# A change to a kernel

A Trainium2 kernel in raw Bass. Each change is traced through the code before it is run; then its result is given, and at the end why.

## The inputs

The reference program's inputs, by name, type and shape:

~~~text
x: float32 [12500, 16]
src: int32 [412500]
dst: int32 [412500]
edge_attr_16: float32 [412500, 16]
edge_type_8: int32 [412500]
edge_type_90: int32 [412500]
L0_gnn_Ws: float32 [16, 16]
L0_gnn_Wa: float32 [1, 48]
L0_gnn_weight: float32 [30, 16, 16]
L0_gnn_w_comp: float32 [90, 30]
L1_gnn_edge_emb: float32 [8, 256]
L1_gnn_w_ih: float32 [48, 16]
L1_gnn_w_hh: float32 [48, 16]
L1_gnn_b_ih: float32 [48]
L1_gnn_b_hh: float32 [48]
~~~

## The kernel

This version passes the check below. Parts that the changes do not touch are left out, as marked.

~~~python
import concourse.bass as bass
from concourse import mybir
from contextlib import ExitStack
F32 = mybir.dt.float32
I32 = mybir.dt.int32
BF16 = mybir.dt.bfloat16
F16 = mybir.dt.float16
ALU = mybir.AluOpType
ACT = mybir.ActivationFunctionType
AX = mybir.AxisListType.X
P = 128
D = 16
EPS = 1e-5
CHUNK = 62
QUAD, DUO = 4, 2
QUADS = 5
class Layer:
    def __init__(self, n, by_act, known, edge_types, kinds, strips, mats, outs, rows):
        self.n, self.by_act, self.known, self.edge_types, self.kinds = n, by_act, known, edge_types, kinds
# ... lines 20 to 22 left out
        self.own = CHUNK - self.share
# ... lines 24 to 27 left out
    def done(self, m, q, duo):
        return m * self.duos + (self.starts[q] // DUO + duo + 1)
def build(nc, x, src, dst, edge_attr, type_8, type_90, Ws, Wa, weight, w_comp,
# ... lines 31 to 34 left out
    CHUNKS = -(-EDGES // (P * CHUNK))
    CHUNKS += CHUNKS % 2
    COLS = CHUNKS * CHUNK
# ... lines 38 to 42 left out
    GROUP = 7
    GROUPS = TILES // GROUP
    REST = 112
    RD = D + 1
# ... lines 47 to 58 left out
    BLOCKS = 8
# ... lines 60 to 63 left out
    STRIP = 32
# ... lines 65 to 69 left out
    with ctx:
# ... lines 71 to 74 left out
        def sem(name):
            return ctx.enter_context(nc.semaphore(name))
        def sems(name):
            return [sem(f"{name}_{h}") for h in range(2)]
# ... lines 79 to 91 left out
        known = t8_sb[:, 0:CHUNKS * DUO * D].bitcast(F32).rearrange("p (c f) -> p c f", f=D)
        dst_sb = sb("dst_sb", [P, COLS + 1], I32)
        dst_before = sb("dst_before", [P, 1], I32)
        whole = sb("whole", [P, COLS])
# ... lines 96 to 98 left out
        earlier = sb("earlier", [P, P])
# ... lines 100 to 114 left out
        emb_sb = sb("emb_sb", [3 * STRIP, D * D])
        type_mats = sb("type_mats", [3 * STRIP, D * D], BF16)
# ... lines 117 to 123 left out
        hot_key = sb("hot_key", [P, 2, BLOCKS, QUAD * P], BF16)
# ... lines 125 to 130 left out
        by_in = sb("by_in", [P, DUO, RD, D])
# ... lines 132 to 178 left out
        val = sb("val", [P, GROUP, D])
# ... lines 180 to 182 left out
        catT = sb("catT", [2 * D + 2, GROUP * P])
        t1_buf = t0_buf[:, :, 0:GROUP * TYPES * D]
        gates = sb("gates", [P, GROUP, 2 * D])
        cand = sb("cand", [P, GROUP, D])
        out_buf = sb("out_buf", [P, 2, GROUP, D])
        ps_table = [ps(f"ps_table_{h}", [P, BANKS, 512]) for h in range(2)]
        ps_misc = ps("ps_misc", [P, 512])
        ps_hist = ps("ps_hist", [P, 512])
        def gate_view(h):
            return ps_table[h][:, 0, 0:GROUP * 4 * D].rearrange("p (t g) -> p t g", g=4 * D)
        pads_set = sem("pads_set")
        consts_set = sem("consts_set")
        weights_in, x_in, edges_in, late_in = sem("weights_in"), sem("x_in"), sem("edges_in"), sem("late_in")
        wab_set, mats_ps, mats_sb, mats_out = sem("wab_set"), sem("mats_ps"), sem("mats_sb"), sem("mats_out")
        rel_in, scores_ps = sem("rel_in"), sem("scores_ps")
        prep = sem("prep")
        flags_set, flags_ps = sem("flags_set"), sem("flags_ps")
        x_parts_set, x_tile_set, rel_parts_set = sem("x_parts_set"), sem("x_tile_set"), sem("rel_parts_set")
        stack_in = sem("stack_in")
        order_set, order_ps, order_flag = sem("order_set"), sem("order_ps"), sem("order_flag")
        xT_ps, xT_sb, t0_ps = sem("xT_ps"), sem("xT_sb"), sem("t0_ps")
        t0_sb = sem("t0_sb")
        t0_out = [sem(f"t0_out_{k}") for k in range(4)]
        idx0_set, rows0_in, rows0_used = sems("idx0_set"), sems("rows0_in"), sems("rows0_used")
        he_in, he_used = sems("he_in"), sems("he_used")
        chunk_step = sem("chunk_step")
        scan0_set, scan0_out = sems("scan0_set"), sems("scan0_out")
        hot_set, hot_used, hist_ps = sems("hot_set"), sems("hot_used"), sem("hist_ps")
        node_step, offset_ps, rows_ps = sem("node_step"), sem("offset_ps"), sem("rows_ps")
        carry_step = sem("carry_step")
        ends_ps, carry_ps, carry_set, fixed = sem("ends_ps"), sem("carry_ps"), sem("carry_set"), sem("fixed")
        gather_begun = sem("gather_begun")
        group0_set, sums0_in, sums0_used = sems("group0_set"), sems("sums0_in"), sem("sums0_used")
        ln_step = sem("ln_step")
        var_set, std_set, y_set = sem("var_set"), sem("std_set"), sem("y_set")
        state_set = sem("state_set")
        yT_ps, yT_sb, t1_ps, t1_sb, t1_out = sem("yT_ps"), sem("yT_sb"), sem("t1_ps"), sem("t1_sb"), sems("t1_out")
        idx1_set, rows1_in, cont_set = sems("idx1_set"), sems("rows1_in"), sem("cont_set")
        scan1_set, scan1_out = sems("scan1_set"), sems("scan1_out")
# ... lines 222 to 227 stand in the diff
        known_in, types_pad_set, types_in = sem("known_in"), sem("types_pad_set"), sem("types_in")
        match_rest = sem("match_rest")
        products_ps, products_used, rows_made = sems("products_ps"), sems("products_used"), sems("rows_made")
        edge_in, edge_step, spread_set = sem("edge_in"), sem("edge_step"), sem("spread_set")
        summed, sums_sb, sums_out = sem("summed"), sem("sums_sb"), sem("sums_out")
        out_set, out_out = sems("out_set"), sems("out_out")
        block = ctx.enter_context(nc.Block())
        def wait_past(eng, signal, value):
            if not (isinstance(value, int) and value <= 0):
                eng.wait_ge(signal, value)
        def col(n):
            return bass.ds(n * CHUNK, CHUNK)
        def tiles(g):
            return bass.ds(g * GROUP, GROUP)
# ... lines 242 to 262 left out
        WEIGHTS_IN, X_IN, EDGES_IN, LATE_IN, HE_IN = 4 * 16, 2 * 16, 10 * 16, 14 * 16, 3 * 16
        SUMS_IN = 16 * GROUP
        layers = [
# ... lines 266 to 270 left out
        def _(sp):
# ... lines 272 to 299 left out
            with nc.allow_non_contiguous_dma(reason="small weights, transposed once"):
                for k in range(3):
                    sp.dma_start(emb_sb[k * STRIP:k * STRIP + TYPES, :], edge_emb).then_inc(late_in, 16)
                sp.dma_start(type_w[:, :, :], edge_emb.rearrange("t (m h) -> h t m", h=D)).then_inc(late_in, 16)
                for w, row, own in ((w_ih, 0, 2 * D), (w_hh, D, 3 * D)):
                    sp.dma_start(gate_w[row:row + D, 0:2 * D], w[0:2 * D, :].rearrange("g i -> i g")
                                 ).then_inc(late_in, 16)
                    sp.dma_start(gate_w[row:row + D, own:own + D], w[2 * D:3 * D, :].rearrange("g i -> i g")
                                 ).then_inc(late_in, 16)
                for b, row, own in ((b_ih, 2 * D, 2 * D), (b_hh, 2 * D + 1, 3 * D)):
                    b = b.rearrange("(a g) -> a g", a=1)
                    sp.dma_start(gate_w[row:row + 1, 0:2 * D], b[:, 0:2 * D]).then_inc(late_in, 16)
                    sp.dma_start(gate_w[row:row + 1, own:own + D], b[:, 2 * D:3 * D]).then_inc(late_in, 16)
                sp.dma_start(scan0[ROWS:ROWS + 1, :], zero_row[:, :]).then_inc(late_in, 16)
                sp.dma_start(scan1[ROWS:ROWS + 1, :], zero_row[:, 0:D]).then_inc(late_in, 16)
# ... lines 315 to 317 left out
            def pair(i):
                for h in range(2):
                    wait_past(sp, he_used[h], i)
                    load_he(i * 2 + h, h)
                    sp.dma_start(he[P - 1:P, h, :, :], he_last[:, col(i * 2 + h), :]).then_inc(he_in[h], 16)
# ... lines 323 to 348 left out
            sp.dma_start(t8_sb[0:REST, 0:COLS], body[0:REST, :]).then_inc(types_in, 16)
            sp.dma_start(t8_sb[REST:P - 1, 0:COLS], body[REST:P - 1, :]).then_inc(types_in, 16)
            sp.dma_start(t8_sb[P - 1:P, 0:LAST], last).then_inc(types_in, 16)
            sum_edges(0, scan0, 2 * D)
            def pair(i):
                for h in range(2):
                    sp.wait_ge(t1_sb, i * 2 + h + 1)
                    sp.dma_start(table1_v[:, tiles(i * 2 + h), :],
                                 t1_buf[:, h, :].rearrange("p (t f) -> p t f", t=GROUP)).then_inc(t1_out[h], 16)
# ... lines 358 to 361 left out
            def pair(i):
                for h in range(2):
                    sp.wait_ge(out_set[h], i + 1)
                    sp.dma_start(out_v[:, tiles(i * 2 + h), :], out_buf[:, h, :, :]).then_inc(out_out[h], 16)
# ... lines 366 to 368 left out
            sp.wait_ge(out_set[0], GROUPS // 2)
            sp.dma_start(out_v[:, tiles(GROUPS - 2), :], out_buf[:, 0, :, :]).then_inc(out_out[0], 16)
            sp.wait_ge(out_set[1], GROUPS // 2)
            sp.dma_start(out_v[:, TILES - GROUP:TILES - 1, :], out_buf[:, 1, 0:GROUP - 1, :]).then_inc(out_out[1], 16)
            sp.dma_start(out[(TILES - 1) * P:NODES, :], out_buf[0:TAIL, 1, GROUP - 1, :]).then_inc(out_out[1], 16)
            sp.wait_ge(out_out[0], 16 * (GROUPS // 2))
            sp.wait_ge(out_out[1], 16 * (GROUPS // 2 + 1))
        @block.gpsimd
        def _(pool):
# ... lines 378 to 412 left out
            def pair(i):
                for h in range(2):
                    pool.wait_ge(idx0_set[h], i + 1)
                    wait_past(pool, rows0_used[h], i)
                    for k in range(4):
                        pool.wait_ge(t0_out[k], 16 * (TILES // 4 + (k >= 2)))
                    gather(rows0[:, h, :, :], table0, idx[:, h, :], layers[0].own, rows0_in[h])
# ... lines 420 to 423 left out
            pool.wait_ge(late_in, LATE_IN)
            def pair(i):
                for h in range(2):
                    pool.wait_ge(group0_set[h], i + 1)
                    wait_past(pool, sums0_used, i * 2 + (h - 1))
                    pool.wait_ge(fixed, 16)
                    gather(sums0[:, h, :, :], scan0, group_row[:, h, :], GROUP, sums0_in[h])
# ... lines 431 to 433 left out
            def pair(i):
                for h in range(2):
                    pool.wait_ge(idx1_set[h], i + 1)
                    wait_past(pool, scan1_set[h], i)
                    for half in range(2):
                        pool.wait_ge(t1_out[half], 16 * (GROUPS // 2))
                    gather(rows1[:, h, :, :], table1, idx[:, h, :], layers[1].own, rows1_in[h])
# ... lines 441 to 444 left out
            def pair(i):
                for h in range(2):
                    pool.wait_ge(group1_set[h], i + 1)
                    wait_past(pool, m_set, i * 2 + (h - 1))
                    pool.wait_ge(fixed, 32)
                    gather(sums1[:, h, :, :], scan1, group_row[:, h, :], GROUP, sums1_in[h])
# ... lines 451 to 454 left out
        def _(pe):
            pe.wait_ge(weights_in, WEIGHTS_IN)
            pe.matmul(ps_misc[0:RELS, 0:D * D], wcT[:, :], basis[:, :], start=True, stop=True).then_inc(mats_ps, 1)
# ... lines 458 to 470 left out
            def pair(i):
                for h in range(2):
                    wait_past(pe, xT_sb, i * 2 + h)
                    transpose_x(i * 2 + h + 1, 1 - h)
                    pe.wait_ge(xT_sb, i * 2 + h + 1)
                    wait_past(pe, t0_sb, i * 2 + (h - 1))
                    for b in range(BANKS):
                        last = pe.matmul(ps_table[h][:, b, 0:BW], xT[:, h, :], rel_stack[:, b * BW:(b + 1) * BW],
                                         start=True, stop=True)
                    last.then_inc(t0_ps, 1)
# ... lines 481 to 488 left out
            for k in range(2):
                last = pe.matmul(ps_misc[0:2 * D, k * P:(k + 1) * P], flag_cols[:, k, :], ident[:, :],
                                 start=True, stop=True)
            last.then_inc(flags_ps, 1)
            pe.matmul(ps_hist[0:TILES, 0:P], zeros_bf[:, 0:TILES], zeros_bf[:, :], start=True, stop=False)
            def count_edges(i, q):
                pe.wait_ge(hot_set[q % 2], i * HOTS + q // 2 + 1)
                for k in range(min(HOT, CHUNK - q % HOTS * HOT)):
                    last = pe.matmul(ps_hist[0:TILES, 0:P], hot_hi[:, q % 2, k // 2, :, k % 2],
# ... lines 498 to 500 left out
            def spread_quad(lay, m, parity, q):
                pe.wait_ge(keys_set[lay.n], m + 1)
                wait_past(pe, match_sb[lay.n], m * QUADS + q)
                for k in range(int(q < lay.known), 2):
                    for c in range(lay.widths[q]):
                        at = lay.starts[q] + c
                        last = pe.transpose(match_bank[:, k, c * P:(c + 1) * P],
                                            match_cols[:, parity, k, at:at + 1].to_broadcast([P, P]), ident_f16[:, :])
                last.then_inc(match_ps[lay.n], 1)
            def products(lay, m, parity, q, duo):
                quad = m * QUADS + q
                pe.wait_ge(match_set[lay.n], quad + 1)
                if lay.by_act < BLOCKS:
# ... lines 514 to 519 stand in the diff
                    wait_past(pe, products_used[lay.n], lay.done(*before, duo))
                    b = lay.half(parity, q)
                    for t, edges in columns:
                        for g in range(BLOCKS):
                            width = len(range(g, TILES, BLOCKS)) * D
                            for part in range(3):
                                pe.matmul(ps_table[duo][:, 0, t * BLOCK_W:t * BLOCK_W + width], hot_key[:, b, g, edges],
# ... lines 527 to 531 left out
                before = (m, q - 1) if q > 0 and duo * DUO < lay.widths[q - 1] else (m - 1, QUADS - 1)
                wait_past(pe, products_used[lay.n], lay.done(*before, duo))
# ... lines 534 to 538 left out
            def chunk_by_products(lay, m, parity, last, between=lambda q: None):
                for q in range(QUADS):
                    if lay.known <= q < QUADS - 1:
                        spread_quad(lay, m, parity, q + 1)
# ... lines 543 to 552 left out
            def pair(i, last=False):
                for h in range(2):
                    def counts(q):
                        for k in COUNT_WITH[q]:
                            count_edges(i, h * HOTS + k)
                    if last and h == 1:
                        for k in range(HOTS):
                            count_edges(i, h * HOTS + k)
                    else:
                        chunk_by_products(layers[0], i * 2 + (h + 1), (h + 1) % 2, last, counts)
# ... lines 563 to 568 left out
            def carries(layer, width):
                pe.wait_ge(carry_step, 1 + 3 * layer)
                pe.transpose(ps_misc[0:width, 0:P], last_state[:, 0:width], ident[:, :]).then_inc(ends_ps, 1)
                pe.wait_ge(carry_step, 3 + 3 * layer)
                pe.transpose(ps_misc[:, P:P + width], carryT[0:width, :], ident[0:width, 0:width]).then_inc(carry_ps, 1)
            carries(0, 2 * D)
            pe.wait_ge(node_step, 2)
            pe.matmul(ps_misc[0:TILES, 2 * P:2 * P + 1], earlier[0:TILES, 0:TILES], node_end[:, P - 1:P],
                      start=True, stop=True).then_inc(offset_ps, 1)
            pe.wait_ge(node_step, 6)
            pe.transpose(ps_misc[:, 3 * P:3 * P + TILES], node_end[:, :], ident[0:TILES, 0:TILES]).then_inc(rows_ps, 1)
            def sum_edges(layer, width):
                def add(c):
                    pe.wait_ge(spread_set, c + (layer * COLS + 1))
                    for b, bank in enumerate(sum_banks):
                        cols = SUM_TILES * width
                        last = pe.matmul(bank[:, 0:cols], edge_lo[:, :], whole[:, b * cols:(b + 1) * cols],
                                         start=isinstance(c, int) and c == 0, stop=isinstance(c, int) and c == COLS - 1)
                    last.then_inc(summed, 1)
                with out_of_order(pe):
                    add(0)
                    with pe.Fori(1, COLS - 1) as c:
# ... lines 591 to 596 stand in the diff
                    last = pe.transpose(bank[0:hi - lo, (k % 4) * P:(k % 4 + 1) * P],
                                        cat[:, h, k, lo:hi], ident[:, :])
                return last
            pe.wait_ge(late_in, LATE_IN)
            def pair(i):
                for h in range(2):
                    pe.wait_ge(y_set, i * 2 + h + 1)
                    turn(h, D, 2 * D).then_inc(yT_ps, 1)
                    pe.wait_ge(yT_sb, i * 2 + h + 1)
                    wait_past(pe, t1_sb, i * 2 + h)
                    for k in range(GROUP):
                        last = pe.matmul(ps_table[h][:, k // 4, (k % 4) * P:(k % 4 + 1) * P],
                                         catT[0:D, k * P:(k + 1) * P], type_cols, start=True, stop=True)
                    last.then_inc(t1_ps, 1)
# ... lines 611 to 618 stand in the diff
                    if not (last and h == 1):
                        chunk_by_products(layers[1], i * 2 + (h + 1), (h + 1) % 2, last)
            pair(0)
            with pe.Fori(1, PAIRS - 1) as i:
# ... lines 623 to 626 left out
            def pair(i):
                for h in range(2):
                    pe.wait_ge(m_set, i * 2 + h + 1)
                    turn(h, 0, 2 * D).then_inc(mT_ps, 1)
                    pe.wait_ge(mT_sb, i * 2 + h + 1)
                    wait_past(pe, pre_set, i * 2 + h)
                    for k in range(GROUP):
                        last = pe.matmul(ps_table[h][:, 0, k * 4 * D:(k + 1) * 4 * D],
                                         catT[:, k * P:(k + 1) * P], gate_w[:, :], start=True, stop=True)
                    last.then_inc(gates_ps, 1)
            pair(0)
            with pe.Fori(1, GROUPS // 2) as i:
                pair(i)
        @block.scalar
        def _(act):
# ... lines 642 to 654 left out
            act.copy(xT[:, 0, :], xT_bank[0]).then_inc(xT_sb, 1)
            def table_tile(t, h, k, stored):
                act.wait_ge(xT_ps, t + 2)
                act.copy(xT[:, 1 - h, :], xT_bank[1 - h]).then_inc(xT_sb, 1)
                act.wait_ge(t0_ps, t + 1)
                wait_past(act, t0_out[k], stored * 16)
                act.copy(t0_tiles[k].rearrange("p (b c) -> p b c", b=BANKS), ps_table[h][:, :, 0:BW]).then_inc(t0_sb, 1)
# ... lines 662 to 669 left out
            def one_hot(lay, m, parity, q):
                quad = m * QUADS + q
                own = slice(0, lay.strips)
                act.wait_ge(match_ps[lay.n], quad + 1)
                if q < lay.known:
                    wait_past(act, products_ps[lay.n], lay.done(m - 1, q, 0))
                    types, last_block = hot_known[:, :], 0
                else:
                    before = (m, q - 2) if q - 2 >= lay.known else (m - 1, q - 2 + QUADS - lay.known)
                    wait_past(act, products_ps[lay.n], lay.done(*before, 1))
                    b = lay.half(parity, q)
                    types, last_block = hot_type[own, b, :], lay.by_act
                    for g in range(BLOCKS):
                        act.activation(hot_key[:, b, g, :], match_bank[:, 0, :], ACT.Abs, bias=less_key[:, g:g + 1])
                act.activation(types, match_bank[own, 1, 0:lay.widths[q] * P], ACT.Abs, bias=less_type[own, lay.n:lay.n + 1]
                               ).then_inc(match_sb[lay.n], 1)
                act.wait_ge(match_sb[lay.n], quad + 1)
                if last_block:
                    last = act.activation(hot_key[:, b, 0:last_block, :], hot_key[:, b, 0:last_block, :], ACT.Relu,
                                          bias=ones[:, 0:1], scale=-1.0)
                if lay.by_act == BLOCKS:
                    last = act.activation(types, types, ACT.Relu, bias=ones[own, 0:1], scale=-1.0)
# ... lines 692 to 698 stand in the diff
                def pair(i, last=False):
                    for h in range(2):
                        m = i * 2 + (h + 1)
                        if not (last and h == 1):
                            for q in range(ahead, QUADS):
                                one_hot(lay, m, 1 - h, q)
                        if not last:
                            for q in range(ahead):
                                one_hot(lay, m + 1, h, q)
                        act.wait_ge(scan_set[h], i + 1)
                        act.dma_start(stored[:, col(i * 2 + h), :], scanned[:, h, :, 0:stored.shape[2]]
                                      ).then_inc(scan_out[h], 16)
                pair(0)
                with act.Fori(1, PAIRS - 1) as i:
# ... lines 713 to 718 stand in the diff
                    act.activation(std[:, :], stat[:, 3, :], ACT.Sqrt).then_inc(std_set, 1)
                    act.wait_ge(y_set, i * 2 + h + 1)
                    act.copy(state[:, tiles(i * 2 + h), :], cat[:, h, :, D:2 * D]).then_inc(state_set, 1)
                    act.wait_ge(yT_ps, i * 2 + h + 1)
                    act.copy(catT[0:D, 0:4 * P], ps_misc[0:D, :])
                    act.copy(catT[0:D, 4 * P:GROUP * P], ps_hist[0:D, 0:(GROUP - 4) * P]).then_inc(yT_sb, 1)
                    act.wait_ge(t1_ps, i * 2 + h + 1)
                    wait_past(act, t1_out[h], i * 16)
                    act.copy(t1_buf[:, h, 0:4 * P], ps_table[h][:, 0, :])
                    act.copy(t1_buf[:, h, 4 * P:GROUP * P], ps_table[h][:, 1, 0:(GROUP - 4) * P]).then_inc(t1_sb, 1)
            pair(0)
# ... lines 730 to 749 stand in the diff
            def step(ins):
                prep_n[0] += 1
                ins.then_inc(prep, 1)
                dve.wait_ge(prep, prep_n[0])
            dve.memset(x_sb[:, TILES - 1, :], 0.0)
            dve.memset(node_parts[:, :, TILES:TILES + 2, :], 0.0)
            dve.memset(emb_sb[:, :], 0.0)
# ... lines 757 to 768 left out
            dve.memset(catT[2 * D:2 * D + 2, :], 1.0)
            dve.memset(node_row[:, TILES:TILES + 2 * GROUP], 0)
            dve.memset(pass_on[:, 0:1], 0.0)
            dve.memset(endsT[:, :], 0.0).then_inc(pads_set, 1)
            def split(value, rest, parts):
                step(dve.tensor_copy(parts[0], value))
                step(dve.tensor_tensor(rest, value, parts[0], ALU.subtract))
                step(dve.tensor_copy(parts[1], rest))
                return dve.tensor_tensor(parts[2], rest, parts[1], ALU.subtract)
# ... lines 778 to 785 left out
            dve.tensor_copy(mats[:, :], ps_misc[0:RELS, 0:D * D]).then_inc(mats_sb, 1)
# ... lines 787 to 813 left out
            def index(lay, n, h, done):
                edges = bass.ds(n * CHUNK, lay.own)
                dve.scalar_tensor_tensor(out=idx[:, h, 0:lay.own], in0=src_sb[:, edges], scalar=float(lay.kinds),
                                         in1=lay.edge_types[:, edges], op0=ALU.mult, op1=ALU.add).then_inc(done[h], 1)
# ... lines 818 to 820 left out
            def pair(i):
                for h in range(2):
                    dve.wait_ge(xT_ps, i * 2 + h + 1)
                    stack_tile(i * 2 + h + 2, h)
# ... lines 825 to 828 left out
            split(rel_rows[:, :, :].rearrange("r i o -> r o i"),
                  whole[0:RELS, 0:RD * D].rearrange("r (o i) -> r o i", i=D),
                  [rel_mats[:, k, :, :] for k in range(3)]).then_inc(product_mats_set[0], 1)
            dve.wait_ge(product_mats_set[0], 1)
# ... lines 833 to 867 left out
            def keys(lay, m, parity, base):
                edges = bass.ds(m * CHUNK + lay.own, lay.share)
                own = slice(0, lay.share)
                dve.tensor_scalar(match_i[:, 0, own], src_sb[:, edges], BLOCKS * P - 1, None, ALU.bitwise_and)
                dve.tensor_scalar(match_i[:, 1, own], src_sb[:, edges], (BLOCKS * P).bit_length() - 1, None,
                                  ALU.logical_shift_right).then_inc(match_step[lay.n], 1)
                dve.wait_ge(match_step[lay.n], base + 1)
                wait_past(dve, match_ps[lay.n], (m - 1) * QUADS)
                dve.tensor_copy(match_cols[:, parity, 0, own], match_i[:, 0, own])
                dve.tensor_copy(match_cols[:, parity, 1, own], lay.edge_types[:, edges])
                dve.tensor_tensor(hot_tile[:, parity, own, :],
                                  match_i[:, 1, own].unsqueeze(2).to_broadcast([P, lay.share, BLOCK_TILES]),
                                  iota_i[:, 0:BLOCK_TILES].unsqueeze(1).to_broadcast([P, lay.share, BLOCK_TILES]),
                                  ALU.is_equal).then_inc(keys_set[lay.n], 1)
            def make_rows(lay, m, half, q, base, between):
                for duo in range(lay.widths[q] // DUO):
                    own = lay.starts[q] + duo * DUO
                    if duo == 1:
                        between(q)
                    def done(k):
                        dve.wait_ge(match_step[lay.n], base + (2 * duo + k))
                    dve.wait_ge(products_ps[lay.n], lay.done(m, q, duo))
# ... lines 890 to 901 left out
                    wait_past(dve, rows_made[lay.n], m * lay.duos + own // DUO)
# ... lines 903 to 906 left out
                    dve.wait_ge(products_used[lay.n], lay.done(m, q, duo))
                    dve.tensor_reduce(lay.rows[:, half, lay.own + own:lay.own + own + DUO, 0:lay.outs],
                                      by_in[:, :, 0:lay.outs, :], AX, ALU.add).then_inc(rows_made[lay.n], 1)
            def rest_one_hot(lay, quad, b):
                if lay.by_act < BLOCKS:
                    dve.wait_ge(match_sb[lay.n], quad + 1)
                    rest, own = slice(lay.by_act, BLOCKS), slice(0, lay.strips)
                    dve.tensor_scalar(hot_key[:, b, rest, :], hot_key[:, b, rest, :], 0.0, None, ALU.is_equal)
                    dve.tensor_scalar(hot_type[own, b, :], hot_type[own, b, :], 0.0, None, ALU.is_equal
                                      ).then_inc(match_rest, 1)
            def chunk_rows(lay, m, parity, last, between=lambda q: None):
                steps = m * ((QUADS - lay.known) * ROW_STEPS + 1) + 1
                for q in range(QUADS):
                    base = steps + (q - lay.known) * ROW_STEPS
                    if q == QUADS - 3 and not last:
                        keys(lay, m + 1, 1 - parity, base)
                    if q >= QUADS - 3 and not last:
                        base = base + 1
                    if q + 1 < QUADS or not last:
                        rest_one_hot(lay, m * QUADS + (q + 1), lay.half(parity, q + 1))
# ... lines 927 to 936 stand in the diff
            def target_parts(i, h):
                targets = dst_sb[:, bass.ds((i * 2 + h) * CHUNK + 1, CHUNK)]
                dve.tensor_scalar(dst_lo_i[:, :], targets, P - 1, None, ALU.bitwise_and)
# ... lines 940 to 945 left out
            def target_hots(i, h, q):
                b = (h * HOTS + q) % 2
                wait_past(dve, hot_used[b], i * HOTS + (h * HOTS + q) // 2)
                edges = slice(q * HOT, min((q + 1) * HOT, CHUNK))
# ... lines 950 to 956 left out
            def edge_scores(i, h):
# ... lines 958 to 962 left out
                dve.tensor_reduce(score[:, :], he_dot[:, :, :], AX, ALU.add).then_inc(he_used[h], 1)
            def weigh_messages(i, h):
                n = i * 2 + h
                dve.wait_ge(he_used[h], i + 1)
                dve.wait_ge(rows_made[0], n * layers[0].duos + layers[0].duos)
                dve.wait_ge(rows0_in[h], i * (16 * layers[0].own) + 16 * layers[0].own)
                index(layers[0], n + 2, h, idx0_set)
                dve.tensor_tensor(score[:, :], score[:, :], rows0[:, h, :, D], ALU.add).then_inc(chunk_step, 1)
# ... lines 971 to 984 left out
            def pair(i, last=False):
                for h in range(2):
# ... lines 987 to 999 left out
                    if last and h == 1:
                        with_quad(0)
                        for k in range(HOTS):
                            target_hots(i, h, k)
                        for q in range(1, QUADS):
                            with_quad(q)
# ... lines 1006 to 1012 stand in the diff
            pair(PAIRS - 1, True)
            pad_edges(t8_sb).then_inc(types_pad_set, 1)
            def carries(layer, width, all_scanned):
# ... lines 1016 to 1018 left out
                dve.tensor_tensor(endsT[0:width, 1:P], ps_misc[0:width, 0:P - 1], take_in[0:width, 1:P], ALU.mult
                                  ).then_inc(carry_step, 1)
                dve.wait_ge(carry_step, 2 + 3 * layer)
                dve.tensor_tensor_scan(carryT[0:width, :], pass_on[0:width, :], endsT[0:width, :], 0.0,
                                       ALU.mult, ALU.add).then_inc(carry_step, 1)
                dve.wait_ge(carry_ps, layer + 1)
                dve.tensor_copy(carry[:, 0:width], ps_misc[:, P:P + width]).then_inc(carry_set, 1)
            carries(0, 2 * D, scan0_set[1])
            dve.wait_ge(hist_ps, 1)
            dve.tensor_copy(degree[:, :], ps_hist[0:TILES, 0:P]).then_inc(node_step, 1)
            dve.wait_ge(node_step, 1)
            dve.tensor_tensor_scan(node_end[:, :], ones[0:TILES, :], degree[:, :], 0.0, ALU.mult, ALU.add
# ... lines 1031 to 1034 left out
            dve.tensor_scalar(node_end[:, :], node_end[:, :], ps_misc[0:TILES, 2 * P:2 * P + 1], float(-1 - ROWS),
                              ALU.add, ALU.add).then_inc(node_step, 1)
# ... lines 1037 to 1039 left out
            dve.tensor_scalar(node_end[:, :], node_end[:, :], float(ROWS), None, ALU.add).then_inc(node_step, 1)
            dve.wait_ge(rows_ps, 1)
            dve.tensor_copy(node_row[:, 0:TILES], ps_misc[:, 3 * P:3 * P + TILES]).then_inc(node_step, 1)
            dve.wait_ge(node_step, 7)
            def sum_edges(layer, width):
                EDGE_STEPS = 3
                def spread(c):
                    def done(k):
                        dve.wait_ge(edge_step, c * EDGE_STEPS + (layer * COLS * EDGE_STEPS + k))
# ... lines 1049 to 1055 left out
                    done(2)
# ... lines 1057 to 1059 left out
                    done(3)
                    dve.wait_ge(edge_in, c * 16 + 16 * (layer * COLS + 1))
                    dve.tensor_tensor(whole[:, 0:TILES * width].rearrange("p (t f) -> p t f", f=width),
# ... lines 1063 to 1065 left out
                with out_of_order(dve):
                    spread(0)
                    with dve.Fori(1, COLS) as c:
# ... lines 1069 to 1071 left out
                    for b, bank in enumerate(sum_banks):
                        last = dve.tensor_copy(whole[:, b * cols:(b + 1) * cols], bank[:, 0:cols])
                    last.then_inc(sums_sb, 1)
                    dve.tensor_copy(node_row[:, 0:TILES], node_id[:, :]).then_inc(node_step, 1)
                    dve.wait_ge(node_step, 8 + layer)
            sum_edges(0, 2 * D)
            def group_rows(g, h, done):
# ... lines 1079 to 1084 stand in the diff
                    return s.unsqueeze(2).to_broadcast([P, GROUP, D])
                dve.tensor_reduce(stat[:, 0, :], val[:, :, :], AX, ALU.add).then_inc(ln_step, 1)
                done(1)
                dve.tensor_scalar(stat[:, 1, :], stat[:, 0, :], -1.0 / D, None, ALU.mult).then_inc(ln_step, 1)
                done(2)
                dve.tensor_tensor(tmp[:, :, :], val[:, :, :], bc(stat[:, 1, :]), ALU.add).then_inc(ln_step, 1)
                done(3)
                dve.tensor_tensor(val[:, :, :], tmp[:, :, :], tmp[:, :, :], ALU.mult).then_inc(ln_step, 1)
                done(4)
                dve.tensor_reduce(stat[:, 2, :], val[:, :, :], AX, ALU.add).then_inc(ln_step, 1)
                done(5)
                dve.tensor_scalar(stat[:, 3, :], stat[:, 2, :], 1.0 / D, EPS, ALU.mult, ALU.add).then_inc(var_set, 1)
                dve.wait_ge(std_set, group + 1)
                dve.reciprocal(stat[:, 0, :], std[:, :]).then_inc(ln_step, 1)
                done(6)
                return dve.tensor_tensor(result, tmp[:, :, :], bc(stat[:, 0, :]), ALU.mult)
            PER0 = 2 + LN_STEPS
            def pair(i):
                for h in range(2):
                    g = i * 2 + h
                    def done(k):
                        dve.wait_ge(ln_step, i * (2 * PER0) + (h * PER0 + k))
                    dve.wait_ge(sums0_in[h], i * SUMS_IN + SUMS_IN)
                    group_rows(g + 2, h, group0_set)
                    wait_past(dve, y_set, g)
                    dve.tensor_tensor(tmp[:, :, :], sums0[:, h, :, D:2 * D],
                                      dst_score[:, tiles(g)].unsqueeze(2).to_broadcast([P, GROUP, D]), ALU.mult
                                      ).then_inc(ln_step, 1)
                    done(1)
                    dve.tensor_tensor(tmp[:, :, :], tmp[:, :, :], sums0[:, h, :, 0:D], ALU.add).then_inc(sums0_used, 1)
                    dve.wait_ge(sums0_used, g + 1)
                    dve.tensor_tensor(val[:, :, :], tmp[:, :, :], x_sb[:, tiles(g), :], ALU.add).then_inc(ln_step, 1)
                    done(2)
                    layernorm(lambda k: done(2 + k), g, cat[:, h, :, D:2 * D]).then_inc(y_set, 1)
# ... lines 1119 to 1140 stand in the diff
                    def with_quad(q):
                        if q == 0:
                            wait_past(dve, scan1_set[1 - h], i + h)
                            continues(n).then_inc(cont_set, 1)
                        if q == 1:
                            dve.wait_ge(cont_set, n + 1)
                            dve.wait_ge(rows_made[1], n * layers[1].duos + layers[1].duos)
                            dve.wait_ge(rows1_in[h], i * (16 * layers[1].own) + 16 * layers[1].own)
                            index(layers[1], n + 2, h, idx1_set)
# ... lines 1150 to 1153 left out
                        if q == 2:
                            last_scan.then_inc(scan1_set[h], 1)
                    if last and h == 1:
                        for q in range(QUADS):
# ... lines 1158 to 1171 stand in the diff
                dve.wait_ge(sums1_in[half], (i + (h + ahead) // 2) * SUMS_IN + SUMS_IN)
                group_rows(g + 2, half, group1_set)
                dve.tensor_copy(cat[:, half, :, 0:D], sums1[:, half, :, :]).then_inc(m_set, 1)
            def pair(i, last=False):
                for h in range(2):
                    g = i * 2 + h
                    pre = gate_view(h)
                    old = cat[:, h, :, D:2 * D]
                    def done(k):
                        dve.wait_ge(ln_step, i * (2 * PER1) + (GROUPS * PER0 + h * PER1 + k))
                    wait_past(dve, out_set[1 - h], i + h)
                    dve.wait_ge(gates_set, g + 1)
                    dve.tensor_tensor(tmp[:, :, :], pre[:, :, 3 * D:4 * D], gates[:, :, 0:D], ALU.mult
# ... lines 1185 to 1203 stand in the diff
                pair(i)
            pair(GROUPS // 2 - 1, True)
INPUTS = ["x", "src", "dst", "edge_attr_16", "edge_type_8", "edge_type_90", "L0_gnn_Ws", "L0_gnn_Wa",
          "L0_gnn_weight", "L0_gnn_w_comp", "L1_gnn_edge_emb", "L1_gnn_w_ih", "L1_gnn_w_hh", "L1_gnn_b_ih",
# ... lines 1208 to 1221 left out
~~~

## The check

Each version is built for the chip and then run in the instruction-level simulator with its race detector on. The run must end, and the outputs must be finite and agree with the reference within bounds. A version can fail by a data race, a semaphore race, a deadlock, NaN or inf, wrong values, a read of memory that it has not written, or a refusal by the build. The simulator fills memory that was never written with NaN and refuses most reads of bytes that still belong to an earlier tile.

## Change 1, to the kernel above

~~~diff
--- before.py
+++ after.py
@@ -222,6 +222,7 @@
         group1_set, sums1_in = sems("group1_set"), sems("sums1_in")
         m_set, mT_ps, mT_sb = sem("m_set"), sem("mT_ps"), sem("mT_sb")
         gates_ps, gates_set, pre_set, cand_set = sem("gates_ps"), sem("gates_set"), sem("pre_set"), sem("cand_set")
+        gates_used = sem("gates_used")
         product_mats_set, node_parts_set = sems("product_mats_set"), sem("node_parts_set")
         match_step = sems("match_step")
         keys_set, match_ps, match_sb, match_set = sems("keys_set"), sems("match_ps"), sems("match_sb"), sems("match_set")
@@ -514,6 +515,9 @@
                     pe.wait_ge(match_rest, quad + 1)
                 if isinstance(m, int) and m == 0 and q == 0:
                     pe.wait_ge(product_mats_set[lay.n], 1)
+                    if lay.n == 1:
+                        pe.wait_ge(node_parts_set, 1)
+                        pe.wait_ge(t1_sb, GROUPS)
                 columns = [(t, slice((duo * DUO + t) * P, (duo * DUO + t + 1) * P)) for t in range(DUO)]
                 if q >= lay.known:
                     before = (m, q - 1) if q > lay.known else (m - 1, QUADS - 1)
@@ -591,6 +595,8 @@
                         add(c)
                     add(COLS - 1)
             sum_edges(0, 2 * D)
+            for q in range(layers[1].known + 1):
+                spread_quad(layers[1], 0, 0, q)
             def turn(h, lo, hi):
                 for k in range(GROUP):
                     bank = ps_misc if k < 4 else ps_hist
@@ -611,8 +617,6 @@
             pair(0)
             with pe.Fori(1, GROUPS // 2) as i:
                 pair(i)
-            for q in range(layers[1].known + 1):
-                spread_quad(layers[1], 0, 0, q)
             chunk_by_products(layers[1], 0, 0, False)
             def pair(i, last=False):
                 for h in range(2):
@@ -692,7 +696,7 @@
                 last.then_inc(match_set[lay.n], 1)
             def chunks_out(lay, stored, scan_set, scan_out):
                 ahead = lay.known + 1
-                for q in range(QUADS):
+                for q in range(1 - lay.known, QUADS):
                     one_hot(lay, 0, 0, q)
                 for q in range(ahead):
                     one_hot(lay, 1, 1, q)
@@ -713,6 +717,7 @@
                     pair(i)
                 pair(PAIRS - 1, True)
             chunks_out(layers[0], scan0_v, scan0_set, scan0_out)
+            one_hot(layers[1], 0, 0, 0)
             def pair(i):
                 for h in range(2):
                     act.wait_ge(var_set, i * 2 + h + 1)
@@ -730,20 +735,27 @@
             with act.Fori(1, GROUPS // 2) as i:
                 pair(i)
             chunks_out(layers[1], scan1_v, scan1_set, scan1_out)
-            def pair(i):
-                for h in range(2):
-                    act.wait_ge(mT_ps, i * 2 + h + 1)
-                    act.copy(catT[0:2 * D, 0:4 * P], ps_misc[0:2 * D, :])
-                    act.copy(catT[0:2 * D, 4 * P:GROUP * P], ps_hist[0:2 * D, 0:(GROUP - 4) * P]).then_inc(mT_sb, 1)
-                    act.wait_ge(gates_ps, i * 2 + h + 1)
+            def rows_out(g):
+                act.wait_ge(mT_ps, g + 1)
+                act.copy(catT[0:2 * D, 0:4 * P], ps_misc[0:2 * D, :])
+                act.copy(catT[0:2 * D, 4 * P:GROUP * P], ps_hist[0:2 * D, 0:(GROUP - 4) * P]).then_inc(mT_sb, 1)
+            def pair(i, last=False):
+                for h in range(2):
+                    g = i * 2 + h
+                    act.wait_ge(gates_ps, g + 1)
+                    wait_past(act, gates_used, g)
                     act.activation(gates[:, :, :], gate_view(h)[:, :, 0:2 * D], ACT.Sigmoid).then_inc(gates_set, 1)
-                    act.wait_ge(pre_set, i * 2 + h + 1)
+                    act.wait_ge(pre_set, g + 1)
                     act.activation(cand[:, :, :], tmp[:, :, :], ACT.Tanh).then_inc(cand_set, 1)
-                    act.wait_ge(var_set, i * 2 + (GROUPS + h + 1))
+                    if not (last and h == 1):
+                        rows_out(g + 1)
+                    act.wait_ge(var_set, g + (GROUPS + 1))
                     act.activation(std[:, :], stat[:, 3, :], ACT.Sqrt).then_inc(std_set, 1)
-            pair(0)
-            with act.Fori(1, GROUPS // 2) as i:
-                pair(i)
+            rows_out(0)
+            pair(0)
+            with act.Fori(1, GROUPS // 2 - 1) as i:
+                pair(i)
+            pair(GROUPS // 2 - 1, True)
         @block.vector
         def _(dve):
             prep_n = [0]
@@ -927,10 +939,6 @@
                     make_rows(lay, m, parity, q, base, between)
                     if q < lay.known:
                         between(q)
-            def first_rows(lay):
-                keys(lay, 0, 0, 0)
-                rest_one_hot(lay, 0, 0)
-                chunk_rows(lay, 0, 0, False)
             STEPS = 5
             def chunk_done(i, h, k):
                 dve.wait_ge(chunk_step, i * (2 * STEPS) + (h * STEPS + k))
@@ -1006,7 +1014,9 @@
                     else:
                         chunk_rows(layers[0], i * 2 + (h + 1), 1 - h, last, with_quad)
             dve.wait_ge(known_in, 16 * CHUNKS * DUO)
-            first_rows(layers[0])
+            keys(layers[0], 0, 0, 0)
+            rest_one_hot(layers[0], 0, 0)
+            chunk_rows(layers[0], 0, 0, False)
             pair(0)
             with dve.Fori(1, PAIRS - 1) as i:
                 pair(i)
@@ -1079,6 +1089,19 @@
                 dve.tensor_copy(group_row[:, h, :], node_row[:, tiles(g)]).then_inc(done[h], 1)
             for h in range(2):
                 group_rows(h, h, group0_set)
+            dve.wait_ge(late_in, LATE_IN)
+            type_parts = [hot_key[0:3 * STRIP, 0, k, 0:D * D] for k in range(3)]
+            step(split(emb_sb[:, :], by_in[0:3 * STRIP, 0, 0:D, :].rearrange("p o i -> p (o i)"), type_parts))
+            for k in range(3):
+                own = slice(k * STRIP, (k + 1) * STRIP)
+                last = dve.tensor_copy(type_mats[own, :], hot_key[own, 0, k, 0:D * D])
+            last.then_inc(product_mats_set[1], 1)
+            dve.wait_ge(product_mats_set[1], 1)
+            dve.wait_ge(types_in, 48)
+            for h in range(2):
+                index(layers[1], h, h, idx1_set)
+            keys(layers[1], 0, 0, 0)
+            rest_one_hot(layers[1], 0, 0)
             LN_STEPS = 6
             def layernorm(done, group, result):
                 def bc(s):
@@ -1119,22 +1142,12 @@
             pair(0)
             with dve.Fori(1, GROUPS // 2) as i:
                 pair(i)
-            dve.wait_ge(types_in, 48)
             for h in range(2):
                 group_rows(h, h, group1_set)
-                index(layers[1], h, h, idx1_set)
                 dve.wait_ge(scan0_out[h], 16 * PAIRS)
-            dve.wait_ge(late_in, LATE_IN)
             dve.wait_ge(state_set, GROUPS)
             split_nodes(state[:, :, :]).then_inc(node_parts_set, 1)
             dve.wait_ge(node_parts_set, 1)
-            type_parts = [hot_key[0:3 * STRIP, 0, k, 0:D * D] for k in range(3)]
-            step(split(emb_sb[:, :], whole[0:3 * STRIP, 0:D * D], type_parts))
-            for k in range(3):
-                own = slice(k * STRIP, (k + 1) * STRIP)
-                last = dve.tensor_copy(type_mats[own, :], hot_key[own, 0, k, 0:D * D])
-            last.then_inc(product_mats_set[1], 1)
-            dve.wait_ge(product_mats_set[1], 1)
             def pair(i, last=False):
                 for h in range(2):
                     n = i * 2 + h
@@ -1158,14 +1171,14 @@
                             with_quad(q)
                     else:
                         chunk_rows(layers[1], n + 1, 1 - h, last, with_quad)
-            first_rows(layers[1])
+            chunk_rows(layers[1], 0, 0, False)
             pair(0)
             with dve.Fori(1, PAIRS - 1) as i:
                 pair(i)
             pair(PAIRS - 1, True)
             carries(1, D, scan1_set[1])
             sum_edges(1, D)
-            PER1 = 5 + LN_STEPS
+            PER1 = 4 + LN_STEPS
             def take_in_sums(i, h, ahead):
                 g, half = i * 2 + (h + ahead), (h + ahead) % 2
                 dve.tensor_copy(cat[:, half, :, D:2 * D], state[:, tiles(g), :])
@@ -1185,19 +1198,19 @@
                                       ).then_inc(ln_step, 1)
                     done(1)
                     dve.tensor_tensor(tmp[:, :, :], pre[:, :, 2 * D:3 * D], tmp[:, :, :], ALU.add).then_inc(pre_set, 1)
+                    if not (last and h == 1):
+                        take_in_sums(i, h, 1)
                     dve.wait_ge(cand_set, g + 1)
                     dve.tensor_tensor(val[:, :, :], old, cand[:, :, :], ALU.subtract).then_inc(ln_step, 1)
                     done(2)
                     dve.tensor_tensor(val[:, :, :], val[:, :, :], gates[:, :, D:2 * D], ALU.mult).then_inc(ln_step, 1)
                     done(3)
-                    dve.tensor_tensor(val[:, :, :], val[:, :, :], cand[:, :, :], ALU.add).then_inc(ln_step, 1)
+                    dve.tensor_tensor(val[:, :, :], val[:, :, :], cand[:, :, :], ALU.add).then_inc(gates_used, 1)
+                    dve.wait_ge(gates_used, g + 1)
+                    dve.tensor_tensor(val[:, :, :], val[:, :, :], old, ALU.add).then_inc(ln_step, 1)
                     done(4)
-                    if not (last and h == 1):
-                        take_in_sums(i, h, 1)
-                    dve.tensor_tensor(val[:, :, :], val[:, :, :], old, ALU.add).then_inc(ln_step, 1)
-                    done(5)
                     wait_past(dve, out_out[h], i * 16)
-                    layernorm(lambda k: done(5 + k), g + GROUPS, out_buf[:, h, :, :]).then_inc(out_set[h], 1)
+                    layernorm(lambda k: done(4 + k), g + GROUPS, out_buf[:, h, :, :]).then_inc(out_set[h], 1)
             take_in_sums(0, 0, 0)
             pair(0)
             with dve.Fori(1, GROUPS // 2 - 1) as i:
~~~

### Trace

1. Hunks in order.
 - A new semaphore `gates_used` appears.
 - PE `products` gains waits on `node_parts_set` and `t1_sb` for layer 1, m=0, q=0.
 - PE's `spread_quad(layers[1], 0, 0, q)` moves from after the y-transpose loop to right after `sum_edges(0, 2 * D)`. It touches `match_bank`, `match_cols` and `match_ps[1]`.
 - ACT: `chunks_out` starts at `1 - lay.known`, and `one_hot(layers[1], 0, 0, 0)` moves before the layernorm loop. It touches `hot_key`, `hot_type`, `match_sb[1]` and `match_set[1]`.
 - The ACT gate loop gets `rows_out(g + 1)` ahead of time, a `gates_used` wait and a peeled last trip.
 - DVE: `first_rows` is inlined for layer 0. For layer 1 the type split, `index`, `keys` and `rest_one_hot` move before the group loop, with `by_in` as scratch instead of `whole`.
 - The DVE gate loop has `PER1` reduced by one, `take_in_sums` earlier, and one increment moved to `gates_used`.

2. Does each quad get one one-hot? `int(q < lay.known)` and the names suggest `known` is 1 for layer 0 and 0 for layer 1; the constructor values are left out. Then layer 0 runs `range(0, QUADS)` as before. Layer 1 runs q=0 early and `range(1, QUADS)` later. PE spreads `range(layers[1].known + 1)`, which is q=0 only. The `match_ps[1]`, `match_sb[1]` and `match_set[1]` counts run 1, 2, 3 in the same order as before.

3. Is there a cycle around the early quad? DVE `keys` increments `keys_set[1]` to 1. PE waits for 1, transposes, and increments `match_ps[1]`. ACT waits for that, increments `match_sb[1]`, then `match_set[1]`. If `by_act < BLOCKS` for layer 1, DVE `rest_one_hot` waits on `match_sb[1]` >= 1, but `keys` stands before it. PE is past `sum_edges(0)`, and ACT is past the layer-0 stores that the sum needs. `late_in` already gates Pool's `sums0` gather. The `types_in` DMAs stand on SP before its `sum_edges(0, scan0, 2 * D)`. No engine waits on a later line of another.

4. Which bank is `match_bank`? Its definition is left out, so each place has to hold.
 - Against the sum banks: DVE copies them out before `keys`, and PE waits on `keys_set[1]`.
 - Against `turn`, which writes `ps_misc` and `ps_hist`: PE waits on `y_set` >= 1. That needs `std_set`, which ACT issues after `act.wait_ge(match_sb[lay.n], quad + 1)`, so the last read of the quad in PSUM has completed.
 - Against t1's matmuls into `ps_table` banks 0 and 1: these come after `yT_sb`, hence after the same point.
 - Against the q=1 spread after the loop: the last `yT_sb` wait covers `ps_misc` and `ps_hist`. Banks 0 and 1 of `ps_table` would need `t1_sb`, which the q=1 spread does not wait for. The old q=0 spread waited only on `keys_set`, which followed `state_set`, and ACT signals that before the t1 copies. A bank there would therefore already have been unordered in the version that passes, so the bank lies elsewhere.

5. `products` for layer 1 writes `ps_table[duo][:, 0, ...]`. `match_set` no longer implies that ACT has finished t1. The line `pe.wait_ge(t1_sb, GROUPS)` supplies that: one increment per group gives GROUPS in all. `pe.wait_ge(node_parts_set, 1)` covers `split_nodes(state...)`, whose increment still follows the loop and `state_set`. `node_parts_set` is a single `sem`, so the operand is legal. `product_mats_set[1]` is waited on already.

6. Type split scratch. `by_in` is `[P, DUO, RD, D]` with RD=17. `by_in[0:3 * STRIP, 0, 0:D, :]` is [96, 16, 16], contiguous, and becomes [96, 256], equal to `emb_sb`. Its last printed reader is DVE's own `tensor_reduce` in `make_rows`, whose `rows_made[0]` DVE has waited for. Every dependent op of the split goes through `step`, and `prep_n` follows program order. Could another engine count `prep`? No such line is printed. `hot_key[.., 0, ..]` is read by `type_mats`' copies, which complete before `keys`. ACT overwrites half 0 only after `keys_set` and `match_ps`. Layer-0 matmul reads of it ended before the `products_ps` counts DVE waited for.

7. `index` before the loop writes `idx[:, h, ...]`. The layer-0 gathers that read it are done by the `rows0_in` waits. `lay.edge_types` comes after `dve.wait_ge(types_in, 48)`. Pool now sees `idx1_set` early but still waits on both `t1_out` halves at `16 * (GROUPS // 2)`, which imply every y and t1 is finished before `rows1` is filled or `table1` read.

8. `keys` writes `match_i`, `match_cols` and `hot_tile` at parity 0. PE's layer-0 reads of `match_cols` precede its last products. `match_step[1]` goes to 1 with base 0, and `chunk_rows` for m=0 starts at steps=1, so the count is unchanged. Whether one of these buffers is a view of something the group loop writes is left out; the printed loop writes only `tmp`, `val`, `stat`, `std`, `cat`, `state`, `catT`, `t1_buf` and `group_row`.

9. Gate loop counts. `ln_step` increments are: tmp product, `old - cand`, product with `gates`, `+ old`, which is 4. Layernorm adds sum, mean, subtract, square, sum and reciprocal, which is 6. That gives 10 = `PER1`, and `done(4 + k)` matches. The add of `cand` moves `gates_used` to g+1, and DVE waits g+1 before reading `val` again.

10. Gate loop cycle, for g=0, a middle trip and the last.
 - ACT after Tanh(0) waits `mT_ps` >= 2. PE's turn(1) needs `m_set` >= 2. DVE gives it in `take_in_sums(0, 0, 1)` right after `pre_set`, before `cand_set`. That needs `sums1_in[1]`, whose Pool gather waits on old `m_set` values only. So it moves on.
 - Middle trip g: the same with g+2, and `var_set` at GROUPS+g+1 follows.
 - Last: `last and h == 1` skips on both engines, so `rows_out` runs 0 to GROUPS-1, matching PE.

11. Gate loop overwrites. `take_in_sums` for g+1 writes `cat[:, 1 - h]`, while `old` is `cat[:, h]`. PE's turn of g-1 on that half finished before `gates_set` of g. `rows_out(g + 1)` writes `catT` after ACT saw `gates_ps` for g. Sigmoid of g+1 overwrites `gates` after `gates_used` >= g+1, set after DVE's last read. `cand` is overwritten only after the next `pre_set`. `tmp` is untouched by `take_in_sums` while Tanh reads it. PE's next gates matmul goes to the other `ps_table` half and waits on `pre_set`.

12. One added semaphore is small beside the 256 on the core, of which some are reserved. No new operand breaks an engine rule: ACT and DVE read PSUM, and Pool does not.

13. Weighing: no fault follows from the printed lines. The riskiest new access is layer 1's first product matmul into `ps_table` bank 0 while ACT may still copy t1 out, closed by `pe.wait_ge(t1_sb, GROUPS)`. The residual risk is in unseen views and the unseen place of `match_bank`. The forecast is a pass.

Verdict before the run: it passes the check (chance of passing: 86 in 100).

### Result

The version passed the check.

## Why change 1 passed

A near version failed with a data race:

~~~text
PsumBankConflict: PSUM bank conflict (core 0): PE WRITE(ps_table_1) and the earlier Activation READ(ps_table_1) both use PSUM bank 3, partitions 0-31, and nothing orders them: the earlier instruction is Activation instruction #2748 and engine PE is only synchronized with Activation instructions through #2747.
Prior Instruction I-10156 : ACT TensorCopy wait:S[t1_out_1]>=R[Activation_tmp_10132] out=[dt.float32@t0_buf_set+1530:[[3060, 128], [1, 512]]] in=[dt.float32@ps_table_1_set:[[1536, 128], [1, 512]]] 
[cut]
~~~

From that version to this one:

~~~diff
--- before.py
+++ after.py
@@ -518,4 +518,5 @@
                     if lay.n == 1:
                         pe.wait_ge(node_parts_set, 1)
+                        pe.wait_ge(t1_sb, GROUPS)
                 columns = [(t, slice((duo * DUO + t) * P, (duo * DUO + t + 1) * P)) for t in range(DUO)]
                 if q >= lay.known:
@@ -1091,5 +1092,5 @@
             dve.wait_ge(late_in, LATE_IN)
             type_parts = [hot_key[0:3 * STRIP, 0, k, 0:D * D] for k in range(3)]
-            step(split(emb_sb[:, :], whole[0:3 * STRIP, 0:D * D], type_parts))
+            step(split(emb_sb[:, :], by_in[0:3 * STRIP, 0, 0:D, :].rearrange("p o i -> p (o i)"), type_parts))
             for k in range(3):
                 own = slice(k * STRIP, (k + 1) * STRIP)
~~~

The place most exposed is PE's first layer-1 product, which writes `ps_table[duo][:, 0, ...]`. Before the change, ACT ran layer 1's first `one_hot` after all the copies out of `ps_table[h]`. Its `match_set[1]` increment, which `products` waits for, therefore also showed those copies done. The change moves `one_hot(layers[1], 0, 0, 0)` ahead of that loop, so `match_set[1]` can reach 1 while copies remain.

`pe.wait_ge(t1_sb, GROUPS)` restores the order. ACT increments `t1_sb` once per group on the second copy, behind `act.copy(t1_buf[:, h, 0:4 * P], ps_table[h][:, 0, :])`.

The near version lacks that wait. Its message names a PE write to `ps_table_1` against ACT's read of 512 fp32 there, a copy waiting on `t1_out_1`, with PE synchronized only through #2747 of #2748. That is the h = 1 copy of bank 0 of `ps_table[1]`. The PE instruction is not printed; likely it is the duo 1 product.

The deciding rule is in the message: two engines on one PSUM bank and the same partitions need an order. The Trainium skill's PSUM page agrees: a TensorE write beside a ScalarE read of one bank and quadrant raises `PSUM_COLLISION`. Neither version is shown on a chip: not run.

The trace in hindsight. Step 5 decided it: it saw that `match_set` lost its meaning and named the `t1_sb` wait that replaces it, and the near run confirms this.

Step 10 is false in "waits on old `m_set` values only". The gather also waits on `group1_set[h]` and `pool.wait_ge(fixed, 32)`; for i = 0, h = 1 the `m_set` wait is for 0 and is skipped. Its conclusion stands: `take_in_sums(0, 0, 0)` waits for `sums1_in[0]`, whose gather is behind `fixed`, and `group1_set` is raised before the loop for the first two groups and by the `take_in_sums` of two groups earlier for the rest.

Steps 2, 4, 6 and 8 rest on left-out lines: the constructor, `match_bank`, `half` and possible views. The pass shows no fault there in the simulator; it does not show where `match_bank` lies. Step 4's "so the bank lies elsewhere" does not follow for `ps_table[0]`: PE's last `yT_sb` wait comes behind ACT's copies out of that half, so the argument rules out only banks 0 and 1 of `ps_table[1]`. Step 8's "writes only" is false too: its list leaves out `sums0`, which Pool gathers into during that loop. Recounting gives 4 + 6 = 10 for `PER1`, as step 9 says.

To carry over. When a producer's step is moved earlier on its queue, list what its semaphore also proved about earlier work there, such as finished PSUM reads, and check that each consumer that relied on it has another wait for that work.
